# A change to a kernel

A Trainium2 kernel in raw Bass. Each change is traced through the code before it is run; then its result is given, and at the end why.

## The inputs

From the reference program:

~~~python
kernel_name = 'mk_recurrent_d1_jaxref_r4_da2846'
_drawn_inputs = setup_inputs
def setup_inputs(seed: int=0):
    np.random.seed(seed)
    _w = jnp.asarray
    def _L0_attn_setup():
        import jax, jax.numpy as jnp
        import numpy as np
        D_IN = 512
        D_OUT = 512
        NUM_HEADS = 16
        HEAD_DIM = D_OUT // NUM_HEADS
        BLOCK_SIZE = 512
        BATCH = 4
        key = jax.random.key(seed)
        k_x, k_q, k_k, k_v, k_o = jax.random.split(key, 5)
        scale = 1.0 / np.sqrt(D_IN)
        return {'x': jax.random.normal(k_x, (BATCH, BLOCK_SIZE, D_IN), dtype=jnp.float32), 'Wq': jax.random.normal(k_q, (D_OUT, D_IN), dtype=jnp.float32) * scale, 'Wk': jax.random.normal(k_k, (D_OUT, D_IN), dtype=jnp.float32) * scale, 'Wv': jax.random.normal(k_v, (D_OUT, D_IN), dtype=jnp.float32) * scale, 'Wo': jax.random.normal(k_o, (D_OUT, D_OUT), dtype=jnp.float32) * scale}
    _L0_attn_in = _L0_attn_setup()
    def _L0_ffn_setup():
        import jax, jax.numpy as jnp
        import numpy as np
        B, S, D, H = (4, 512, 512, 2048)
        def fwht(x):
            orig_shape = x.shape
            n = orig_shape[-1]
            x = x.reshape(-1, n)
            h = 1
            while h < n:
                xb = x.reshape(-1, n // (2 * h), 2, h)
                a = xb[:, :, 0, :]
                b = xb[:, :, 1, :]
                x = jnp.stack([a + b, a - b], axis=2).reshape(-1, n)
                h *= 2
            scale = jnp.asarray(1.0 / np.sqrt(n), dtype=x.dtype)
            return (x * scale).reshape(orig_shape)
        key = jax.random.key(seed)
        kx, k1, k2, k3 = jax.random.split(key, 4)
        x = jax.random.normal(kx, (B, S, D), dtype=jnp.float32)
        W1 = jax.random.normal(k1, (H, D), dtype=jnp.float32) * (1.0 / np.sqrt(D))
        W2 = jax.random.normal(k2, (D, H), dtype=jnp.float32) * (1.0 / np.sqrt(H))
        W3 = jax.random.normal(k3, (H, D), dtype=jnp.float32) * (1.0 / np.sqrt(D))
        return {'x': x, 'W1': W1, 'W2': W2, 'W3': W3}
    _L0_ffn_in = _L0_ffn_setup()
    _d = {'L0_attn_x': _L0_attn_in['x'], 'L0_attn_Wq': _L0_attn_in['Wq'], 'L0_attn_Wk': _L0_attn_in['Wk'], 'L0_attn_Wv': _L0_attn_in['Wv'], 'L0_attn_Wo': _L0_attn_in['Wo'], 'L0_ffn_W1': _L0_ffn_in['W1'], 'L0_ffn_W2': _L0_ffn_in['W2'], 'L0_ffn_W3': _L0_ffn_in['W3']}
    _x0 = _d['L0_attn_x']
    _d['L0_attn_x'] = jax.random.normal(jax.random.fold_in(jax.random.key(seed), 1), (2, 1024, 512), dtype=_x0.dtype)
    del _x0
    return _d
def setup_inputs(seed=0):
    import zlib
    import numpy as np
    out = dict(_drawn_inputs(seed))
    spreads = {}
    factors = {}
    for name, (base, spread) in spreads.items():
        noise = np.random.default_rng([zlib.crc32(name.encode()), seed]).standard_normal(out[name].shape)
        drawn = base * np.exp(spread * noise) if base else spread * noise
        out[name] = jnp.asarray(drawn.astype(out[name].dtype))
    for name, factor in factors.items():
        out[name] = (out[name] * factor).astype(out[name].dtype)
    return out
~~~

## The kernel

This version passes the check below. Parts that the changes do not touch are left out, as marked.

~~~python
import concourse.bass as bass
from concourse import mybir
from contextlib import ExitStack
import itertools
F32 = mybir.dt.float32
F32R = mybir.dt.float32r
F16 = mybir.dt.float16
BF16 = mybir.dt.bfloat16
ALU = mybir.AluOpType
ACT = mybir.ActivationFunctionType
AX = mybir.AxisListType
P = 128
B, S, D = 2, 1024, 512
HID = 2048
NH, DH = 16, 32
KT = D // P
JT = HID // P
NT = S // P
W = 512
NC = S // W
TPC = W // P
SCALE = float(DH) ** -0.5
EPS = 1e-5
ONES_AFTER = [3, 4, 5]
X_TOP = 2048.0
W2_SCALE = 0.5 * float(HID) ** -0.5
MASKED = -1e38
VC = 66
VN = 2 * DH + 1
STACK = 3 * DH
STACK_LOADS = 3 * 16
QK_STORES = 2 * 16
STEPS = [(c, k) for c in range(NC) for k in range(TPC * (c + 1))]
NS = len(STEPS)
MAX_ORDER = [7, 0, 5, 1, 6, 2, 4, 3]
NE = 4
SLOTS = NH * NS
DRAIN = 6
CT_AT = 0
FFN_PRE = 8
MAX_AT = [-3, -2, -1, 0, 1, 3, 4, 5]
FIRST_MAX_AT = [None, None, 0, 1, 2, 3, 4, 5]
MT_AT = 7
V_TOP = 1024.0
LOWEST = -3e38
CTX_AT = [7, 10, 15]
COPY_AT = [8, 4]
SQUARES_AT = 11
SCALE_AT, HIGH_AT = [1, 2], [2, 3]
WO_AT = [1, 2, 7, 9]
WV_ABS_AFTER = {5: (0, 1), 6: (2, 3)}
BOUND_AFTER = 9
WV_AT = {10: (0, 1), 11: (2, 3)}
MAX_BEFORE = {1: [0], 2: [1, 2], 3: [3, 4], 4: [5, 6], 5: [7]}
MT_BEFORE = 7
NB = 4
GROUPS = 4
LAST_SLAB_AT = 4
GMM = 3 * KT
FFN_SHARE = [4, 5, 4, 3, 5, 3, 4, 4, 4, 3, 5, 4]
X_PARTS = [(0, 1), (1, 2), (2, 3), (3, 4), (4, 6), (6, 8)]
XT_AFTER = {4: (4,), 5: (5,), 6: (6, 7)}
X16_AFTER = {2: (0,), 3: (1,), 4: (2, 3), 7: (6, 7), 8: (4,), 9: (5,)}
X16_ORDER = [t for g in sorted(X16_AFTER) for t in X16_AFTER[g]]
SCAN_AFTER = {10: (1,), 13: (2, 3)}
SQUARES_AFTER = {8: (0,), 13: (1,)}
SQUARES_OF_V = {4: (2,), 5: (3,)}
SCAN_FIRST, SCAN_GROUP = 4, 2
SPLIT_WK_AFTER, ROOT_AFTER = 1, 2
BUSY_FIRST, BUSY_LAST = 42, 6
STATS_AT = [(0, 1), (1, 1)]
NORM_AT = [(1, 0), (2, 0)]
FFN_ALL = NH * GROUPS * GMM
def ffn_upto(g):
    even, last = SLOTS - NS, SLOTS + 2
    if g < even:
        return FFN_PRE + (g + 1) // NS * GROUPS * GMM + sum(FFN_SHARE[:(g + 1) % NS])
    done = FFN_PRE + even * GROUPS * GMM // NS
    return min(FFN_ALL, done + (FFN_ALL - done) * (g + 1 - even) // (last + 1 - even))
def ffn_slot(i):
    return next(g for g in range(-1, SLOTS + DRAIN) if ffn_upto(g) > i)
def build(nc, x, wq, wk, wv, wo, w1w3, w2, hadamard, out):
    qk_parts = nc.dram_tensor("qk_parts", [4, D, S], F32R, kind="Internal").ap()
    w2b_dram = nc.dram_tensor("w2_butterflied", [JT, P, D], F32, kind="Internal").ap()
    g_dram = nc.dram_tensor("w2_transformed", [2, P, JT, D], F32R, kind="Internal").ap()
    ctx = ExitStack()
    with ctx:
        def sb(name, shape, dt, stack=ctx):
            return stack.enter_context(nc.sbuf_tensor(name, shape, dt))
        def bank(name, banks=1):
            return ctx.enter_context(nc.psum_tensor(name, [P, banks, W], F32))
        def sem(name):
            return ctx.enter_context(nc.semaphore(name))
# ... lines 94 to 117 left out
        with ExitStack() as r:
            qk_st = [sb(f"qk_st{i}", [P, 2, S], F32R, r) for i in (1, 2)]
        wo_hi = sb("wo_hi", [P, KT, D], F32R)
        wo_lo = sb("wo_lo", [P, KT, D], F32R)
        with ExitStack() as r:
            widths = [min(W, (c + 1) * W - k * P) for c, k in STEPS]
# ... lines 124 to 155 left out
        g_hi, g_lo = [sb("g_hi0", [P, JT // 2, D], F32R)], [sb("g_lo0", [P, JT // 2, D], F32R)]
        ct_hi = [sb(f"ct_hi{i}", [P, KT, P], F32R) for i in range(2)]
        ct_lo = [sb(f"ct_lo{i}", [P, KT, P], F32R) for i in range(2)]
        g_hi.append(sb("g_hi1", [P, JT // 2, D], F32R))
        g_lo.append(sb("g_lo1", [P, JT // 2, D], F32R))
# ... lines 161 to 164 left out
        F = [bank("f0"), bank("f1")]
        SB = [bank("s0"), bank("s1")]
        M = bank("m", 2)
        X = bank("xs")
        O = bank("o")
# ... lines 170 to 200 left out
        ffn_ps, tanh_done, gate_done, hidden_done = (
            sem(n) for n in ("ffn_ps", "tanh_done", "gate_done", "hidden_done"))
        ct_ps, ct_hi_done, ct_lo_done, attn_ps, attn_done = (
            sem(n) for n in ("ct_ps", "ct_hi_done", "ct_lo_done", "attn_ps", "attn_done"))
        w2_hi, w2_lo = ([v[:].rearrange("p k c -> p (k c)")[:, i * D:(i + 1) * D] for i in range(2)]
                        for v in (h_hi[1], h_lo[1]))
# ... lines 207 to 219 left out
        NQ = 2 * KT
        def split_no(b, i):
            return b * NQ + i
        raw = [*stage, w13[:, 0, :], w13[:, 1, :]]
        def weights_loaded(b, i):
            return (b * len(range(i % 5, NQ, 5)) + i // 5 + 1) * 16
        def begin_at_one(e, *counters):
            for s in counters:
                e.sem_inc(s, 1)
        def after(e, s, count):
            if count > 0:
                e.wait_ge(s, count)
        ENGINES = 5
        def end_phase(e, n):
            e.drain().then_inc(phase_done, 1)
            e.wait_ge(phase_done, ENGINES * n)
        QK_GROUPS = ([(c, m, o) for c in range(NC - 1) for m in range(2) for o in range(KT)]
                     + [(NC - 1, m, o) for o in range(KT) for m in range(2)])
        NQK = len(QK_GROUPS)
        NG = NQK + NT
        FIRST_HEAD_GROUP = NQK - 2 * KT + 1
        FIRST_STACK = FIRST_HEAD_GROUP + 2
        def group_bank(g):
            return (F[0], O if g < NQK else SB[0], X if g < NQK else O, F[1])[g % 4][:, 0, :]
        def xt_bank(t):
            return (SB[0][:, 0, :], SB[1][:, 0, :], M[:, 0, :], M[:, 1, :])[t % 4]
        def w13_sum_bank(n):
            return X[:, 0, W - len(scan_groups[n]):W]
        scan_groups = [range(1), range(1, SCAN_FIRST)] + [range(t, t + SCAN_GROUP) for t in range(SCAN_FIRST, NH, SCAN_GROUP)]
        SUM_PLAN = {-1: 1, **{scan_groups[n][-1] - SCAN_FIRST + 1: n for n in range(2, len(scan_groups))}}
        def scan_tile(t):
            if t < SCAN_FIRST:
                return (w13[:], stages[:, 0:2, :], wv_raw[:, 0:2, :], wv_raw[:, 2:4, :])[t]
            return scan[:]
        def tiles_of(n):
            return slice(scan_groups[n][0], scan_groups[n][-1] + 1)
        def scale_steps(t):
            return 5 * next(n + 1 for n, tiles in enumerate(scan_groups) if t in tiles)
        def x16_no(b, t):
            return b * NT + X16_ORDER.index(t) + 1
        def score_cols(c, k):
            need, end = max(c * W, k * P), (c + 1) * W
            return min(need, end - 2 * P), need, end
        def max_parts(t):
            half = (t + 1) * P // 2
            if t >= TPC:
                return M[:].rearrange("p b w -> p (b w)")[:, W - half:W + half], [(0, half), (half, 2 * half)]
            return X[:, 0, 0:(t + 1) * P], [(0, (t + 1) * P)]
        def masked_by_matmul(n):
            return 0 < n < NH
        def ct_bank(t):
            return (X[:, 0, :], M[:, 1, :])[t] if t < 2 else SB[t % 2][:, 0, :]
        def had_bank(a):
            return (X, O)[a % 2][:, 0, :]
        def diagonal(s):
            c, k = STEPS[s]
            return k - c * TPC if k >= c * TPC else None
        def stacks_loaded(n):
            b, j = divmod(n, NH)
            return (b * len(range(j % 3, NH, 3)) + j // 3 + 1) * STACK_LOADS
        def load_stack(sp, n):
            for part, of in enumerate((slice(0, 3, 2), slice(0, 4, 3), slice(1, 3))):
                sp.dma_start(qk_st[n % NH % 3][part * DH:(part + 1) * DH].bitcast(F32),
                             qk_parts[of, n % NH * DH:(n % NH + 1) * DH, :].rearrange("w d s -> d w s").bitcast(F32)
                             ).then_inc(stack_in[n % NH % 3], 16)
        def masks_before(n, s):
            return n * NT + sum(diagonal(i) is not None for i in range(s))
        def hidden_part(n, c):
            return hidden[:, n % NH:n % NH + 1, c * W:(c + 1) * W]
        def max_slots(j):
            return [max(0, at + NS * (j - 1)) for at in MAX_AT] if j > 1 else FIRST_MAX_AT
        MAX_PLAN = {}
        for j in range(1, NH):
            for r, at in enumerate(max_slots(j)):
                if at is not None:
                    MAX_PLAN.setdefault(at, []).append((j, r))
        CTX_PLAN = {}
        for q in range(0, SLOTS, TPC):
            at = min(q // NS * NS + CTX_AT[q % NS // TPC], SLOTS + 2)
            CTX_PLAN.setdefault(at, []).append((q, q + TPC))
        MT_PLAN = {NS * (j - 1) + MT_AT: j for j in range(1, NH)}
        WO_PLAN = {SLOTS - NS + at: kt for kt, at in enumerate(WO_AT)}
        GROUP_PLAN = {}
# ... lines 303 to 307 left out
        def _(sp):
            begin_at_one(sp, *y_stored)
            def load_weight(b, i):
                if i >= 5:
                    sp.wait_ge(split_lo, split_no(b, i) - 4)
                sp.dma_start(raw[i % 5], (wq, wk)[i // KT][i % KT * P:(i % KT + 1) * P, :]
                             ).then_inc(weight_in[i % 5], 16)
            def load_first(b):
                xv = x[b].rearrange("(t p) d -> p t d", p=P)
                def load_part(i):
                    at = slice(*X_PARTS[i])
                    sp.dma_start(xb[:, at, :], xv[:, at, :]).then_inc(x_loaded[i], 16)
# ... lines 320 to 328 left out
            def load_slab(s):
                if s >= 2:
                    sp.wait_ge(wht_stored, (s - 1) * 16)
                sp.dma_start(wht_in[s % 2][:], w2[:, :, s * P:(s + 1) * P].rearrange("a p d -> p a d")
                             ).then_inc(wht_loaded[s % 2], 16)
            def store_slab(s):
                sp.wait_ge(wht_step, (s + 1) * 16)
                sp.dma_start(w2b_dram[:, :, s * P:(s + 1) * P].rearrange("a p d -> p a d"), wht_in[s % 2][:]
                             ).then_inc(wht_stored, 16)
            SLABS = {9: (store_slab, 0), 12: (load_slab, 2), 15: (store_slab, 1)}
            def project(b):
                for i in range(5 if b == 0 else NQ - 1, NQ):
                    load_weight(b, i)
                if b > 0:
# ... lines 343 to 371 left out
            def scan_w13(t):
                if t > SCAN_FIRST:
                    sp.wait_ge(w13_sum, t)
                elif t == 1:
                    sp.wait_ge(split_lo, NQ)
                elif t == 2:
                    sp.wait_ge(wv_lo_done, KT)
                sp.dma_start(scan_tile(t), w1w3[t]).then_inc(scan_in[t % 3], 16)
            def load_w13(n):
                after(sp, w13_lo_done, 4 * n)
                after(sp, wo_lo_done, n // NH * KT)
                if n % NH == 0:
                    sp.wait_ge(split_lo, split_no(n // NH, 5))
                sp.dma_start(w13[:], w1w3[n % NH]).then_inc(w13_in, 16)
            def store_maxima(n):
                sp.wait_ge(m_lo_done, n + 1)
                for row, part in ((STACK, m_hi), (STACK + 1, m_lo)):
                    sp.dma_start(q_st[n % NH % 3][row:row + 1, :].rearrange("o (t p) -> o t p", p=P).bitcast(F32),
                                 part[:].bitcast(F32)).then_inc(m_in, 16)
            def heads(b):
# ... lines 392 to 408 left out
                for half in range(2):
                    after(sp, wo_lo_done, b * KT + 2 * half if half else 0)
                    sp.dma_start(w13[:], wo[half * 2 * P:(half + 1) * 2 * P, :].rearrange("(k p) d -> p k d", p=P)
                                 ).then_inc(wo_in, 16)
# ... lines 413 to 420 left out
            def load_w2b(a):
                sp.dma_start(raw[a % 5], w2b_dram[a]).then_inc(w2_in[a % 5], 16)
            def tail(b):
                if b == 0:
                    for a in range(0, JT, 2):
# ... lines 426 to 430 left out
                        for part, src in ((0, g_hi), (1, g_lo)):
                            sp.dma_start(g_dram[part, :, a:a + 2, :].bitcast(F32), src[half][:, at:at + 2, :].bitcast(F32)
                                         ).then_inc(g_stored, 16)
                else:
                    sp.wait_ge(g_stored, JT * 16)
                    sp.wait_ge(pv_done, B * NH * NS)
# ... lines 437 to 441 left out
                def load_x(t, i):
                    sp.dma_start(x_in[i][:], x[b, bass.ds(t * P, P), :]).then_inc(x_again[i], 16)
                def store_y(tp, i):
                    sp.wait_ge(y_done[i], tp + (b * NT // 2 + 1))
                    sp.dma_start(out[b, bass.ds((tp * 2 + i) * P, P), :], y[i][:]).then_inc(y_stored[i], 16)
# ... lines 447 to 473 left out
        def _(pool):
# ... lines 475 to 485 left out
            def slab_step(s, st, half, part):
                if s == D // P - 1:
                    src, dst = (wht_in[1], wht_in[0]) if st % 2 == 0 else (wht_in[0], wht_in[1])
                elif s == 2 and st >= 2:
                    src, dst = (wht_in[0], wht_in[1]) if st % 2 == 0 else (wht_in[1], wht_in[0])
                else:
                    src, dst = (wht_in[s % 2], wht_mid) if st % 2 == 0 else (wht_mid, wht_in[s % 2])
                h = 1 << st
                sv = src[:].rearrange("p (g two h) d -> p g two (h d)", two=2, h=h)
# ... lines 495 to 504 left out
                if n > 1:
                    at = (slice(None), slice(part * n // 2, (part + 1) * n // 2))
                    o, a, c = dv[at][:, :, half, :], sv[at][:, :, 0, :], sv[at][:, :, 1, :]
                else:
                    at = slice(part * h * P // 2, (part + 1) * h * P // 2)
                    o, a, c = dv[:, :, half, at], sv[:, :, 0, at], sv[:, :, 1, at]
                pool.tensor_tensor(o, a, c, ALU.subtract if half else ALU.add).then_inc(wht_step, 1)
            def transform_slab(s, stages=4):
                for st in range(stages):
                    for half in range(2):
                        for part in range(2):
                            slab_step(s, st, half, part)
            def mask(q):
                pool.wait_ge(exp_done, q + 1)
                pool.sem_inc(mask_begun, 1)
                e = expd[q % NE][:, 0:P]
                pool.affine_select(out=e, in_=e, compare_op=ALU.is_ge, fill=0.0, base=0, pattern=[[1, P]],
                                   channel_multiplier=-1).then_inc(mask_done, 1)
            def w13_low(n, piece):
                pool.wait_ge(w13_hi_done, 2 * n + piece // 2 + 1)
                at = (slice(None), piece // 2, slice(piece % 2 * (D // 2), (piece % 2 + 1) * (D // 2)))
                pool.wait_ge(w13_scaled, 2 * n + piece // 2 + 1)
                pool.tensor_tensor(w13_lo[n % 2][at], w13[at], w13_hi[n % 2][at], ALU.subtract
                                   ).then_inc(w13_lo_done, 1)
            def combine(n, c):
                pool.wait_ge(o_copied, n * NC + c + 1)
                pool.tensor_tensor(o_sb[c][:, :, 0:DH], o_sb[c][:, :, 0:DH], o_sb[c][:, :, DH:2 * DH], ALU.add
                                   ).then_inc(sum_done, 1)
                pool.wait_ge(rden_done, n * NC + c + 1)
                pool.wait_ge(sum_done, n * NC + c + 1)
                j = n % NH
                pool.tensor_tensor(ctx_nat[:, c * TPC:(c + 1) * TPC, j * DH:(j + 1) * DH], o_sb[c][:, :, 0:DH],
                                   rden[c][:].unsqueeze(2).broadcast_to([P, TPC, DH]), ALU.mult
                                   ).then_inc(ctx_done, 1)
            late = iter([(st, half, part) for st in range(2, 4) for half in range(2) for part in range(2)])
            def late_steps(count):
                for st, half, part in itertools.islice(late, count):
                    slab_step(2, st, half, part)
# ... lines 543 to 582 left out
        def _(act):
            def split_weight(b, i):
                act.wait_ge(weight_in[i % 5], weights_loaded(b, i))
                act.activation(w_hi[i // KT][:, i % KT, :], raw[i % 5], ACT.Copy).then_inc(split_hi, 1)
            def split_wv(b, kt):
                act.wait_ge(wv_scaled, b * KT + kt + 1)
                act.activation(w_hi[2][:, kt, :], wv_raw[:, kt, :], ACT.Copy).then_inc(wv_hi_done, 1)
            def root(b, half):
                c = slice(half * TPC, (half + 1) * TPC)
                act.wait_ge(var_done, 2 * b + half + 1)
                act.activation(std[:, c], var[:, c], ACT.Sqrt).then_inc(sqrt_done, 1)
            def xt(b, t):
                act.wait_ge(xt_ps, b * NT + t + 1)
                if b > 0 and t == 0:
                    act.wait_ge(h_used[0], 1 + b * NT)
                act.activation(xt_hi[:, :, t * P:(t + 1) * P], xt_bank(t).rearrange("p (k c) -> p k c", k=KT),
                               ACT.Copy).then_inc(xt_hi_done, 1)
            def x16(b, t):
                act.wait_ge(xt_lo_done, b * NT + t + 1)
                act.activation(x16_hi[:, :, t * P:(t + 1) * P], xt_bank(t).rearrange("p (k c) -> p k c", k=KT),
                               ACT.Copy, scale=X_TOP).then_inc(x16_hi_done, 1)
            def project(b):
                def qk(g):
                    act.wait_ge(proj_ps, b * NG + g + 1)
                    if b > 0 or g >= NB:
                        act.wait_ge(qk_stored[g % NB], (b * NQK + g) // NB * QK_STORES)
                    act.activation(qk_hi[g % NB][:], group_bank(g), ACT.Copy,
                                   scale=SCALE if QK_GROUPS[g][1] == 0 else 1.0).then_inc(proj_hi_done, 1)
                if b == 0:
                    root(b, 0)
# ... lines 613 to 652 left out
            def scale_w13(n, m):
                act.wait_ge(w13_in, (n + 1) * 16)
                if n < NH:
                    act.wait_ge(w13_scale_step, scale_steps(n))
                act.activation(w13[:, m, :], w13[:, m, :], ACT.Copy, scale=w13_scale[:, n % NH:n % NH + 1]
                               ).then_inc(w13_scaled, 1)
            def exp(q):
                c, k = STEPS[q % NS]
                start, need, end = score_cols(c, k)
                act.wait_ge(scores_ps, q + 1)
                after(act, p_lo_done, q - NE + 1)
                act.activation(expd[q % NE][:, 0:end - need], SB[q % 2][:, 0, need - start:end - start],
                               ACT.Exp).then_inc(exp_done, 1)
            def probs_hi(q):
                n, s = divmod(q, NS)
                _, need, end = score_cols(*STEPS[s])
                act.wait_ge(exp_done, q + 1)
                if diagonal(s) is not None:
                    act.wait_ge(mask_done, masks_before(n, s) + 1)
                after(act, pv_done, q - NS + 1)
                act.activation(p_hi[s][:], expd[q % NE][:, 0:end - need], ACT.Copy
                               ).then_inc(p_hi_done, 1)
            def copy_o(n, c):
                act.wait_ge(pv_done, n * NS + (NS if c else TPC))
                after(act, ctx_done, (n - 1) * NC + c + 1)
                act.activation(o_sb[c][:], O[:, 0, 0:TPC * VN].rearrange("p (t v) -> p t v", v=VN), ACT.Copy
                               ).then_inc(o_copied, 1)
            def tanh(n, c):
                act.wait_ge(ffn_ps, n * GROUPS + 2 * c + 1)
                if n == 3 * KT and c == 0:
                    act.wait_ge(wht_step, D // P * 16)
                if n == 3 * KT + 2 and c == 0:
                    act.wait_ge(wht_stored, D // P * 16)
                after(act, w13_scale_step, scale_steps(n) if n < NH else 0)
                act.activation(hidden_part(n, c), F[0][:], ACT.Tanh, scale=w13_half[:, n % NH:n % NH + 1]).then_inc(tanh_done, 1)
            def w13_squares(n):
                if n == 0:
                    act.wait_ge(w13_in, 16)
                else:
                    act.wait_ge(scan_in[n % 3], (n + 2) // 3 * 16)
                act.wait_ge(ssq_ready, 1)
                act.activation(scan_tile(n) if n else w13_hi[0][:], scan_tile(n), ACT.Square,
                               accum_out=w13_ssq[:, n:n + 1]).then_inc(w13_sum, 1)
            def w13_high(n, m):
                after(act, ffn_ps, (n - 1) * GROUPS)
                act.wait_ge(w13_scaled, 2 * n + m + 1)
                act.activation(w13_hi[n % 2][:, m, :], w13[:, m, :], ACT.Copy).then_inc(w13_hi_done, 1)
            def maxima_hi(n):
                act.wait_ge(mt_ps, n + 1)
                if n - 1 in SUM_PLAN:
                    act.wait_ge(w13_sum_ps, SUM_PLAN[n - 1] + 1)
                after(act, m_in, n * 32)
                act.activation(m_hi[:], X[0:NT, 0, 0:P], ACT.Copy, scale=-1.0).then_inc(m_hi_done, 1)
            def heads(b):
# ... lines 707 to 709 left out
                for i in range(NB):
                    act.wait_ge(qk_stored[i], (b + 1) * (NQK // NB) * QK_STORES)
                for g in range(SLOTS + DRAIN):
                    j, s = divmod(g, NS)
                    if s == COPY_AT[0] and j < NH:
                        copy_o(n0 + j, 0)
                    if s == COPY_AT[1] and j > 0:
                        copy_o(n0 + j - 1, 1)
                    if g < SLOTS:
                        exp(n0 * NS + g)
                    if 1 <= g <= SLOTS:
                        probs_hi(n0 * NS + g - 1)
                    for jf, c, m in GROUP_PLAN.get(g - 1, []):
# ... lines 723 to 731 left out
                    if g - 1 in MT_PLAN:
                        maxima_hi(n0 + MT_PLAN[g - 1])
                    if 0 <= g - SLOTS - CT_AT - 1 < 2:
                        ct_high(b, g - SLOTS - CT_AT - 1)
            def ct_high(b, t):
                act.wait_ge(ct_ps, b * NT + t + 1)
                if t >= 2:
                    act.wait_ge(attn_ps, b * NT + t - 1)
                act.activation(ct_hi[t % 2][:], ct_bank(t).rearrange("p (k c) -> p k c", k=KT),
                               ACT.Copy).then_inc(ct_hi_done, 1)
            def tail(b):
                def hidden_hi(t, halves=(0, 1)):
                    for i in halves:
                        act.wait_ge(h_used[i], 1 + t + b * NT)
                        act.activation(h_hi[i][:], hidden[:, i * (JT // 2):(i + 1) * (JT // 2), bass.ds(t * P, P)],
                                       ACT.Copy).then_inc(h_hi_done[i], 1)
                def w2_high(a):
                    act.wait_ge(w2_in[a % 5], (a // 5 + 1) * 16)
                    if a >= 2:
                        act.wait_ge(had_ps, a - 1)
                    act.activation(w2_hi[a % 2], raw[a % 5], ACT.Copy).then_inc(w2_hi_done, 1)
                def attn_copy(t):
                    act.wait_ge(attn_ps, b * NT + t + 1)
                    act.activation(ctx_nat[:, t, :], M[:, t % 2, :], ACT.Copy).then_inc(attn_done, 1)
# ... lines 756 to 775 left out
                def gate(tp, i):
                    act.wait_ge(h_used[1], 1 + tp * 2 + (i + 1 + b * NT))
                    act.wait_ge(y_stored[i], 1 + (tp + b * NT // 2) * 16)
                    act.activation(y[i][:], F[i][:, 0, :], ACT.Tanh, scale=0.5).then_inc(silu_t, 1)
# ... lines 780 to 802 left out
        def _(dve):
            begin_at_one(dve, *silu_a)
            def split_weight(b, i):
                dve.wait_ge(split_hi, split_no(b, i) + 1)
                hi, lo = w_hi[i // KT], w_lo[i // KT]
                dve.tensor_tensor(lo[:, i % KT, :], raw[i % 5], hi[:, i % KT, :].bitcast(F32),
                                  ALU.subtract).then_inc(split_lo, 1)
            def wv_absolute(kt):
                if kt == 0:
                    dve.wait_ge(wv_in, 16)
                w = wv_raw[:, kt, :]
                dve.scalar_tensor_tensor(w_lo[2][:, kt, :], w, -1.0, w, ALU.mult, ALU.max).then_inc(wv_abs, 1)
            def scale_of_v(step):
                bits = v_scale[:].bitcast(mybir.dt.int32)
                if step == 0:
                    dve.wait_ge(bound_ps, KT)
                    dve.tensor_scalar(v_scale[:], M[:, 0, :], 1e-30, 2.0 / V_TOP, ALU.max, ALU.mult
                                      ).then_inc(v_scale_step, 1)
                elif step == 1:
                    dve.wait_ge(v_scale_step, 1)
                    dve.tensor_scalar(bits, bits, 0x7F800000, 0x7F800000, ALU.bitwise_and, ALU.bitwise_xor
                                      ).then_inc(v_scale_step, 1)
                else:
                    dve.wait_ge(unscale_ps, 1)
                    dve.reciprocal(v_unscale[:], M[:, 1, :].rearrange("p (k c) -> p k c", k=KT)[:, :, 0]
                                   ).then_inc(unscale_done, 1)
            def scale_wv(b, kt):
                dve.wait_ge(v_scale_step, 2)
                dve.wait_ge(wv_in, (b + 1) * 16)
                dve.tensor_tensor(wv_raw[:, kt, :], wv_raw[:, kt, :], v_scale[:], ALU.mult).then_inc(wv_scaled, 1)
            def split_wv(b, kt):
                dve.wait_ge(wv_hi_done, b * KT + kt + 1)
                dve.tensor_tensor(w_lo[2][:, kt, :], wv_raw[:, kt, :], w_hi[2][:, kt, :].bitcast(F32),
                                  ALU.subtract).then_inc(wv_lo_done, 1)
            def statistics(b, half):
                for t in range(half * TPC, (half + 1) * TPC):
                    for i, (first, _) in enumerate(X_PARTS):
                        if first == t:
                            dve.wait_ge(x_loaded[i], (b + 1) * 16)
                    dve.bn_stats(stats[:, t, :], xb[:, t, :]).then_inc(stats_done, 1)
# ... lines 843 to 862 left out
            def xt(b, t):
                dve.wait_ge(xt_hi_done, b * NT + t + 1)
                at = (slice(None), slice(None), slice(t * P, (t + 1) * P))
                dve.tensor_tensor(xt_lo[at], xt_bank(t).rearrange("p (k c) -> p k c", k=KT),
                                  xt_hi[at].bitcast(F32), ALU.subtract).then_inc(xt_lo_done, 1)
            def x16(b, t):
                dve.wait_ge(x16_hi_done, x16_no(b, t))
                at = (slice(None), slice(None), slice(t * P, (t + 1) * P))
                dve.scalar_tensor_tensor(x16_lo[at], xt_bank(t).rearrange("p (k c) -> p k c", k=KT), X_TOP,
                                         x16_hi[at], ALU.mult, ALU.subtract).then_inc(x16_lo_done, 1)
# ... lines 873 to 888 left out
            def project(b):
                def qk(g):
                    dve.wait_ge(proj_hi_done, b * NG + g + 1)
                    ps, hi = group_bank(g), qk_hi[g % NB][:].bitcast(F32)
                    dve.scalar_tensor_tensor(qk_lo[g % NB][:], ps, SCALE if QK_GROUPS[g][1] == 0 else 1.0, hi,
                                             ALU.mult, ALU.subtract).then_inc(proj_lo_done, 1)
                if b == 0:
# ... lines 896 to 959 left out
            def maxima_lo(n):
                dve.wait_ge(m_hi_done, n + 1)
                dve.scalar_tensor_tensor(m_lo[:], X[0:NT, 0, 0:P], -1.0, m_hi[:].bitcast(F32), ALU.mult,
                                         ALU.subtract).then_inc(m_lo_done, 1)
            def probs_lo(q):
                s = q % NS
                _, need, end = score_cols(*STEPS[s])
                dve.wait_ge(p_hi_done, q + 1)
                dve.tensor_tensor(p_lo[s][:], expd[q % NE][:, 0:end - need], p_hi[s][:], ALU.subtract
                                  ).then_inc(p_lo_done, 1)
            def split_wo(b, kt):
                if kt == 0:
                    dve.wait_ge(scores_ps, (b * NH + NH - 1) * NS)
                dve.wait_ge(wo_in, (b * 2 + kt // 2 + 1) * 16)
                dve.tensor_scalar(wo_hi[:, kt, :], w13[:, kt % 2, :], v_unscale[:, kt:kt + 1], None, ALU.mult
                                  ).then_inc(wo_hi_done, 1)
                dve.wait_ge(wo_hi_done, b * KT + kt + 1)
                dve.scalar_tensor_tensor(wo_lo[:, kt, :], w13[:, kt % 2, :], v_unscale[:, kt:kt + 1],
                                         wo_hi[:, kt, :].bitcast(F32), ALU.mult, ALU.subtract
                                         ).then_inc(wo_lo_done, 1)
            def denominators(n, c):
                dve.wait_ge(o_copied, n * NC + c + 1)
                dve.reciprocal(rden[c][:], o_sb[c][:, :, 2 * DH]).then_inc(rden_done, 1)
            def gate(n, c):
                dve.wait_ge(tanh_done, n * NC + c + 1)
                dve.scalar_tensor_tensor(hidden_part(n, c), hidden_part(n, c), 1.0, F[0][:], ALU.add, ALU.mult
                                         ).then_inc(gate_done, 1)
            def hide(n, c):
                dve.wait_ge(gate_done, n * NC + c + 1)
                dve.wait_ge(ffn_ps, n * GROUPS + 2 * c + 2)
                after(dve, w13_scale_step, scale_steps(n) if n < NH else 0)
                dve.scalar_tensor_tensor(hidden_part(n, c), hidden_part(n, c), w13_unscale[:, n % NH:n % NH + 1],
                                         F[1][:], ALU.mult, ALU.mult).then_inc(hidden_done, 1)
            def heads(b):
                n0 = b * NH
                for g in range(SLOTS + DRAIN):
                    j, s = divmod(g, NS)
                    for jm, r in MAX_PLAN.get(g - 1, []):
                        maxima(n0 + jm, r)
                    if 1 <= g <= SLOTS:
                        probs_lo(n0 * NS + g - 1)
                    if s == COPY_AT[0] and j < NH:
# ... lines 1002 to 1004 left out
                    for jf, c, m in GROUP_PLAN.get(g - 1, []):
                        if m == 0:
                            gate(n0 + jf, c)
                        else:
                            hide(n0 + jf, c)
                    if g - 1 in WO_PLAN:
                        split_wo(b, WO_PLAN[g - 1])
                    if g - 1 in MT_PLAN:
                        maxima_lo(n0 + MT_PLAN[g - 1])
                        if b == 0 and MT_PLAN[g - 1] - 1 in SUM_PLAN:
                            scale_of_w13(SUM_PLAN[MT_PLAN[g - 1] - 1])
                    if 0 <= g - SLOTS - CT_AT - 1 < 2:
                        ct_low(b, g - SLOTS - CT_AT - 1)
            def ct_low(b, t):
                dve.wait_ge(ct_hi_done, b * NT + t + 1)
                dve.tensor_tensor(ct_lo[t % 2][:], ct_bank(t).rearrange("p (k c) -> p k c", k=KT),
                                  ct_hi[t % 2][:].bitcast(F32), ALU.subtract).then_inc(ct_lo_done, 1)
            def tail(b):
                def hidden_lo(t, halves=(0, 1)):
                    for i in halves:
                        dve.wait_ge(h_hi_done[i], t + (b * NT + 1))
                        dve.tensor_tensor(h_lo[i][:],
                                          hidden[:, i * (JT // 2):(i + 1) * (JT // 2), bass.ds(t * P, P)],
                                          h_hi[i][:].bitcast(F32), ALU.subtract).then_inc(h_lo_done[i], 1)
                def w2_low(a):
                    dve.wait_ge(w2_hi_done, a + 1)
                    if a >= 2:
                        dve.wait_ge(had_ps, a - 1)
                    dve.tensor_tensor(w2_lo[a % 2], raw[a % 5], w2_hi[a % 2].bitcast(F32), ALU.subtract
                                      ).then_inc(w2_lo_done, 1)
# ... lines 1035 to 1076 left out
                    for i in range(KT):
                        split_weight(b + 1, i)
                    for t in range(TPC):
                        xt(b + 1, t)
                finish(NT // 2 - 1, 1)
            dve.wait_ge(const_ready, 6)
            for b in range(B):
                project(b)
                heads(b)
                tail(b)
            end_phase(dve, 1)
        @block.tensor
        def _(pe):
            begin_at_one(pe, *h_used)
            def three(o, a_hi, a_lo, b_hi, b_lo, first, last):
                pe.matmul(o, a_hi, b_hi, start=first, stop=False)
                pe.matmul(o, a_hi, b_lo, start=False, stop=False)
                return pe.matmul(o, a_lo, b_hi, start=False, stop=last)
            def transpose_xn(b, t):
                pe.wait_ge(xn_done, b * NT + t + 1)
                if t >= 4:
                    pe.wait_ge(x16_lo_done, x16_no(b, t - 4))
                for kt in range(KT):
                    mm = pe.transpose(xt_bank(t)[:, kt * P:(kt + 1) * P], xb[:, t, kt * P:(kt + 1) * P],
                                      ident[:])
                mm.then_inc(xt_ps, 1)
            def keep_busy(times):
                for _ in range(times):
                    pe.transpose(F[1][:, 0, 0:P], ident[:], ident[:])
            def project(b):
                def first_groups():
                    def products(g, p):
                        r = QK_GROUPS[g][2]
                        w, v = (w_hi, w_hi, w_lo)[p][0], (xt_hi, xt_lo, xt_hi)[p]
                        for kt in range(KT):
                            if g == 0 and p == 0:
                                pe.wait_ge(split_hi, split_no(b, kt) + 1)
                            if g == 0 and p == 2:
                                pe.wait_ge(split_lo, split_no(b, kt) + 1)
                            mm = pe.matmul(group_bank(g), w[:, kt, r * P:(r + 1) * P], v[:, kt, 0:W],
                                           start=p == 0 and kt == 0, stop=p == 2 and kt == KT - 1)
                        return mm
                    if b > 0:
                        pe.wait_ge(silu_a[0], 1 + b * (NT // 2))
                    pe.wait_ge(xt_hi_done, b * NT + TPC)
                    products(0, 0)
                    pe.wait_ge(xt_lo_done, b * NT + TPC)
                    products(0, 1)
                    products(1, 0)
                    products(1, 1)
                    products(0, 2).then_inc(proj_ps, 1)
                    products(1, 2).then_inc(proj_ps, 1)
                def group(g):
                    if g >= 4:
                        pe.wait_ge(proj_lo_done, b * NG + g - 3)
                    elif b > 0 and g == 3:
                        pe.wait_ge(silu_a[1], 1 + b * (NT // 2))
                    o = group_bank(g)
                    if g < NQK:
                        c, m, r = QK_GROUPS[g]
                        pe.wait_ge(xt_lo_done, b * NT + (c + 1) * TPC)
                        pe.wait_ge(split_lo, split_no(b, (m + 1) * KT))
                    else:
                        t, m = g - NQK, 2
                        pe.wait_ge(wv_lo_done, (b + 1) * KT)
                    for kt in range(KT):
                        if g < NQK:
                            a = [w[m][:, kt, r * P:(r + 1) * P] for w in (w_hi, w_lo)]
                            v = [xt[:, kt, c * W:(c + 1) * W] for xt in (xt_hi, xt_lo)]
                        else:
                            a = [xt[:, kt, t * P:(t + 1) * P] for xt in (xt_hi, xt_lo)]
                            v = [w[m][:, kt, :] for w in (w_hi, w_lo)]
                        mm = three(o, *a, *v, kt == 0, kt == KT - 1)
                    mm.then_inc(proj_ps, 1)
                if b == 0:
                    keep_busy(BUSY_FIRST)
                    for t in range(TPC):
                        transpose_xn(b, t)
                    keep_busy(BUSY_LAST)
                first_groups()
                for g in range(2, NG):
                    if g - NQK in MAX_BEFORE:
                        pe.wait_ge(proj_lo_done, b * NG + NQK)
                        pe.wait_ge(unscale_done, 1)
                        for r in MAX_BEFORE[g - NQK]:
                            maxima(b * NH, r)
                    if g - NQK == MT_BEFORE:
                        transpose_maxima(b * NH)
                        if b == 0:
                            sum_of_squares(1)
                    group(g)
                    for t in XT_AFTER.get(g, ()):
                        transpose_xn(b, t)
                    if b == 0 and g == BOUND_AFTER:
                        bound_of_v()
                    if b == 0 and g == 3 * KT:
                        transpose_v_scale()
                    if b == 0 and g == NQK:
                        pe.wait_ge(proj_lo_done, NQK - 1)
                        sum_of_squares(0)
                for r in range(FIRST_MAX_AT.count(None)):
                    maxima(b * NH + 1, r)
                pe.wait_ge(proj_lo_done, (b + 1) * NG - 3)
                ffn(b * NH, 0, FFN_PRE)
            def bound_of_v():
                pe.wait_ge(ones_ready, 2)
                pe.wait_ge(xt_lo_done, NT)
                pe.wait_ge(x16_lo_done, x16_no(0, 6))
                for kt in range(KT):
                    pe.wait_ge(wv_abs, kt + 1)
                    pe.matmul(M[:, 0, :], ones_r[:], w_lo[2][:, kt, :], start=kt == 0, stop=kt == KT - 1
                              ).then_inc(bound_ps, 1)
            def transpose_v_scale():
                pe.wait_ge(v_scale_step, 2)
                pe.wait_ge(x16_lo_done, x16_no(0, 7))
                for kt in range(KT):
                    mm = pe.transpose(M[:, 1, kt * P:(kt + 1) * P], v_scale[:, kt * P:(kt + 1) * P], ident[:])
                mm.then_inc(unscale_ps, 1)
            def sum_of_squares(n):
                pe.wait_ge(w13_sum, scan_groups[n][-1] + 1)
                pe.matmul(w13_sum_bank(n), ones_r[:].bitcast(F32), w13_ssq[:, tiles_of(n)], start=True, stop=True
                          ).then_inc(w13_sum_ps, 1)
            def maxima(n, r):
                t, q, k = MAX_ORDER[r], q_st[n % NH % 3], k_st[n % NH % 3]
                if r == 0:
                    pe.wait_ge(stack_in[n % NH % 3], stacks_loaded(n))
                if r == 1:
                    after(pe, m_lo_done, n)
                else:
                    after(pe, max_done, n * NT + r - 1)
                if r == 1 and n == 0:
                    pe.wait_ge(w13_scale_step, 1)
                if r == 1 and n - 2 in SUM_PLAN:
                    pe.wait_ge(w13_scale_step, 5 * SUM_PLAN[n - 2] + 1)
                bank, parts = max_parts(t) if t else (X[:, 0, 0:2 * P], [(0, 2 * P)])
                for at, end in parts:
                    mm = pe.matmul(bank[:, at:end], q[0:STACK, t * P:(t + 1) * P], k[0:STACK, at:end],
                                   start=True, stop=True)
                if masked_by_matmul(n):
                    mm = pe.matmul(bank[:, t * P:(t + 1) * P], ident_b[:], causal[:, S - P:S], start=False, stop=True,
                                   skip_group_check=True)
                mm.then_inc(max_ps, 1)
            def transpose_maxima(n):
                pe.wait_ge(max_done, (n + 1) * NT)
                pe.transpose(X[0:NT, 0, 0:P], mx[n % 2][:], ident[:]).then_inc(mt_ps, 1)
            def scores(q):
                n, s = divmod(q, NS)
                c, k = STEPS[s]
                start, _, end = score_cols(c, k)
                if s == 0:
                    pe.wait_ge(m_in, (n + 1) * 32)
                after(pe, exp_done, q - 1)
                pe.matmul(SB[q % 2][:, 0, 0:end - start], k_st[n % NH % 3][0:STACK + 2, k * P:(k + 1) * P],
                          q_st[n % NH % 3][0:STACK + 2, start:end], start=True, stop=True).then_inc(scores_ps, 1)
            def context(q):
                n, s = divmod(q, NS)
                c, k = STEPS[s]
                _, need, end = score_cols(c, k)
                if s == 0 and n % NH == 0:
                    pe.wait_ge(proj_lo_done, (n // NH + 1) * NG)
                if k == 0:
                    after(pe, o_copied, n * NC + c)
                pe.wait_ge(p_lo_done, q + 1)
                v = vparts[:, k, n % NH, 0:VN]
                for t in range(need // P, end // P):
                    at = t * P - need
                    first = (t - c * TPC) * VN
                    pe.matmul(O[:, 0, first:first + VN], p_hi[s][:, at:at + P], v, start=k == 0 and t == c * TPC, stop=False,
                              skip_group_check=True)
                    mm = pe.matmul(O[:, 0, first + DH:first + VN], p_lo[s][:, at:at + P], v[:, DH:VN], start=False,
                                   stop=t == k,
                                   skip_group_check=True)
                mm.then_inc(pv_done, 1)
            def ffn(n, first, end):
                for i in range(first, end):
                    g, k = divmod(i, GMM)
                    c, m = divmod(g, 2)
                    kt, p = divmod(k, 3)
                    if i == 0:
                        pe.wait_ge(w13_lo_done, 4 * (n + 1))
                    if g == 1 and k == 0 and n % NH == 0:
                        pe.wait_ge(proj_lo_done, (n // NH + 1) * NG)
                    if k == 0:
                        after(pe, hidden_done if m else gate_done, n * NC + c)
                    w = (w13_hi, w13_hi, w13_lo)[p][n % 2][:, m, kt * P:(kt + 1) * P]
                    v = (x16_hi, x16_lo, x16_hi)[p][:, kt, c * W:(c + 1) * W]
                    mm = pe.matmul(F[m][:, 0, :], w, v, start=k == 0, stop=k == GMM - 1)
                    if k == GMM - 1:
                        mm.then_inc(ffn_ps, 1)
            def heads(b):
                n0 = b * NH
                pe.wait_ge(ones_ready, 4 * (b + 1) + 1)
                pe.wait_ge(proj_lo_done, (b + 1) * NG - 2)
                def some_ffn(at, upto):
                    while at < upto:
                        j, i = divmod(at, GROUPS * GMM)
                        end = min(GROUPS * GMM, i + upto - at)
                        ffn(n0 + j, i, end)
                        at += end - i
                for g in range(SLOTS + DRAIN):
                    if g < SLOTS and g % 2 == 0:
                        scores(n0 * NS + g)
                        scores(n0 * NS + g + 1)
                    at = ffn_upto(g - 1)
                    kept = 1 if (g in CTX_PLAN or b == 0 and g in MAX_PLAN) and g < SLOTS else 0
                    some_ffn(at, ffn_upto(g) - kept)
                    for jm, r in MAX_PLAN.get(g, []):
                        maxima(n0 + jm, r)
                    for first, end in CTX_PLAN.get(g, []):
                        for q in range(first, end):
                            context(n0 * NS + q)
                    if g in MT_PLAN:
                        transpose_maxima(n0 + MT_PLAN[g])
                        if b == 0 and MT_PLAN[g] - 1 in SUM_PLAN:
                            sum_of_squares(SUM_PLAN[MT_PLAN[g] - 1])
                    some_ffn(ffn_upto(g) - kept, ffn_upto(g))
                    if g == SLOTS + CT_AT:
                        pe.wait_ge(ctx_done, (n0 + NH - 1) * NC + 1)
                        pe.wait_ge(max_done, (n0 + NH) * NT)
                        pe.wait_ge(m_lo_done, n0 + NH)
                        for t in range(2):
                            transpose_ctx(b, t)
            def transpose_ctx(b, t):
                if t == 2:
                    pe.wait_ge(exp_done, (b + 1) * NH * NS)
                if t >= 4:
                    pe.wait_ge(ct_lo_done, b * NT + t - 1)
                if t == TPC:
                    pe.wait_ge(ctx_done, (b + 1) * NH * NC)
                for kt in range(KT):
                    mm = pe.transpose(ct_bank(t)[:, kt * P:(kt + 1) * P],
                                      ctx_nat[:, t, kt * P:(kt + 1) * P], ident[:])
                mm.then_inc(ct_ps, 1)
            def tail(b):
                def hadamard_128(a):
                    if a == 0:
                        pe.wait_ge(had_ready, 1)
                    if a == 1:
                        pe.wait_ge(o_copied, NH * NC)
                    pe.wait_ge(w2_lo_done, a + 1)
                    if a >= 2:
                        pe.wait_ge(g_lo_done, a - 1)
                    pe.matmul(had_bank(a), had_r[:], w2_hi[a % 2], start=True, stop=False)
                    pe.matmul(had_bank(a), had_r[:], w2_lo[a % 2], start=False, stop=True
                              ).then_inc(had_ps, 1)
                def attention_out(t):
                    if t == 0:
                        pe.wait_ge(wo_lo_done, (b + 1) * KT)
                    pe.wait_ge(ct_lo_done, b * NT + t + 1)
                    if t >= 2:
                        pe.wait_ge(attn_done, b * NT + t - 1)
                    for kt in range(KT):
                        mm = three(M[:, t % 2, :], ct_hi[t % 2][:, kt, :], ct_lo[t % 2][:, kt, :],
                                   wo_hi[:, kt, :], wo_lo[:, kt, :], kt == 0, kt == KT - 1)
                    mm.then_inc(attn_ps, 1)
                for t in range(NT):
                    attention_out(t)
                    if t + 2 < NT:
                        transpose_ctx(b, t + 2)
                    if b == 0:
                        hadamard_128(2 * t)
                        hadamard_128(2 * t + 1)
                def down(tp, i):
                    t = tp * 2 + i
                    pe.wait_ge(silu_a[i], 1 + tp + b * NT // 2)
                    for h in range(2):
                        pe.wait_ge(h_lo_done[h], t + (b * NT + 1))
                        if b == 0 and t == 0:
                            pe.wait_ge(g_lo_done, (h + 1) * (JT // 2))
                        if b > 0 and t == 0:
                            pe.wait_ge(g_in[h], 32)
                        for k in range(JT // 2):
                            j = h * (JT // 2) + k
                            mm = three(F[i][:, 0, :], h_hi[h][:, k, :], h_lo[h][:, k, :], g_hi[h][:, k, :],
                                       g_lo[h][:, k, :], j == 0, j == JT - 1)
                        mm.then_inc(h_used[h], 1)
                pe.wait_ge(hidden_done, (b + 1) * NH * NC)
                for tp in range(NT // 2):
                    for i in range(2):
                        if b + 1 < B and tp * 2 + i == NT - 1:
                            pe.wait_ge(attn_done, (b + 1) * NT)
                            for t in range(TPC):
                                transpose_xn(b + 1, t)
                        down(tp, i)
            pe.wait_ge(const_ready, 6)
            for b in range(B):
                project(b)
                heads(b)
                tail(b)
            end_phase(pe, 1)
def kernel(L0_attn_x, L0_attn_Wq, L0_attn_Wk, L0_attn_Wv, L0_attn_Wo, L0_ffn_W1, L0_ffn_W2, L0_ffn_W3):
    import numpy as np
    import concourse.bacc as bacc
    from concourse.bass_utils import run_bass_kernel_spmd
    def tiles(w):
        w = np.asarray(w).reshape(JT, P, KT, P)
        return np.ascontiguousarray(w.transpose(0, 3, 2, 1)).reshape(JT, P, D)
    sylvester = np.ones((1, 1), np.float32)
    while sylvester.shape[0] < P:
        sylvester = np.block([[sylvester, sylvester], [sylvester, -sylvester]])
    arrays = {
        "x": np.ascontiguousarray(L0_attn_x),
        "wq": np.ascontiguousarray(np.asarray(L0_attn_Wq).T),
        "wk": np.ascontiguousarray(np.asarray(L0_attn_Wk).T),
        "wv": np.ascontiguousarray(np.asarray(L0_attn_Wv).T),
        "wo": np.ascontiguousarray(np.asarray(L0_attn_Wo).T),
        "w1w3": np.ascontiguousarray(np.stack([tiles(L0_ffn_W1), tiles(L0_ffn_W3)], axis=2)),
        "w2": np.ascontiguousarray(np.asarray(L0_ffn_W2).T).reshape(JT, P, D),
        "hadamard": np.ascontiguousarray(sylvester),
    }
    nc = bacc.Bacc("TRN2", target_bir_lowering=False, num_devices=1)
    args = [nc.dram_tensor(n, a.shape, mybir.dt.from_np(a.dtype), kind="ExternalInput").ap()
            for n, a in arrays.items()]
    out = nc.dram_tensor("out", (B, S, D), F32, kind="ExternalOutput").ap()
    build(nc, *args, out)
    r = run_bass_kernel_spmd(nc, [arrays], core_ids=[0])
    return r.results[0]["out"]
~~~

## The check

Each version is built for the chip and then run in the instruction-level simulator with its race detector on. The run must end, and the outputs must be finite and agree with the reference within bounds. A version can fail by a data race, a semaphore race, a deadlock, NaN or inf, wrong values, a read of memory that it has not written, or a refusal by the build. The simulator fills memory that was never written with NaN and refuses most reads of bytes that still belong to an earlier tile.

## Change 1, to the kernel above

~~~diff
--- before.py
+++ after.py
@@ -1274,9 +1274,11 @@
                         ffn(n0 + j, i, end)
                         at += end - i
                 for g in range(SLOTS + DRAIN):
-                    if g < SLOTS and g % 2 == 0:
+                    if g < SLOTS - 2 and g % 2 == 0:
                         scores(n0 * NS + g)
                         scores(n0 * NS + g + 1)
+                    elif SLOTS - 2 <= g < SLOTS:
+                        scores(n0 * NS + g)
                     at = ffn_upto(g - 1)
                     kept = 1 if (g in CTX_PLAN or b == 0 and g in MAX_PLAN) and g < SLOTS else 0
                     some_ffn(at, ffn_upto(g) - kept)
@@ -1322,12 +1324,17 @@
                 def attention_out(t):
                     if t == 0:
                         pe.wait_ge(wo_lo_done, (b + 1) * KT)
-                    pe.wait_ge(ct_lo_done, b * NT + t + 1)
+                    pe.wait_ge(ct_hi_done, b * NT + t + 1)
                     if t >= 2:
                         pe.wait_ge(attn_done, b * NT + t - 1)
                     for kt in range(KT):
-                        mm = three(M[:, t % 2, :], ct_hi[t % 2][:, kt, :], ct_lo[t % 2][:, kt, :],
-                                   wo_hi[:, kt, :], wo_lo[:, kt, :], kt == 0, kt == KT - 1)
+                        for w in (wo_hi, wo_lo):
+                            pe.matmul(M[:, t % 2, :], ct_hi[t % 2][:, kt, :], w[:, kt, :],
+                                      start=kt == 0 and w is wo_hi, stop=False)
+                    pe.wait_ge(ct_lo_done, b * NT + t + 1)
+                    for kt in range(KT):
+                        mm = pe.matmul(M[:, t % 2, :], ct_lo[t % 2][:, kt, :], wo_hi[:, kt, :],
+                                       start=False, stop=kt == KT - 1)
                     mm.then_inc(attn_ps, 1)
                 for t in range(NT):
                     attention_out(t)
~~~

### Trace

1. The diff, hunk by hunk.
   - Hunk A, PE `heads`: the pair `scores(g)`, `scores(g+1)` on even g is kept for `g < SLOTS - 2`. At the last two slots each call issues one `scores`. Touched: banks SB[0] and SB[1], `exp_done`, `scores_ps`, `q_st`, `k_st`.
   - Hunk B1, PE `attention_out`: the first wait becomes `ct_hi_done` at b*NT+t+1 instead of `ct_lo_done`.
   - Hunk B2: the `three` calls become eight matmuls of `ct_hi` against `wo_hi` and `wo_lo`, then a wait on `ct_lo_done`, then four matmuls of `ct_lo` against `wo_hi`. Touched: `M[:, t % 2, :]`, `ct_hi`, `ct_lo`, `attn_ps`.

2. Hunk A, counts. NC = 2 and TPC = 4, so STEPS has 4 + 8 = 12 entries, NS = 12 and SLOTS = 192. The pairs now run at g = 0, 2, ..., 188 and cover q up to 189. g = 190 issues 190 and g = 191 issues 191. Each q appears once and in order, so `scores_ps` still reaches 192 per batch.

3. Hunk A, ordering. Does slot 190 now contain PE work that needs scores(191)?
   - CTX_PLAN for the last head (q = 180, 184, 188) gives slots 187, 190 and min(195, 194) = 194. At g = 190 context(184..187) therefore precedes scores(191).
   - context(187) waits `p_lo_done` 188, which comes from exp(187). context(184) has k = 0 and waits `o_copied` n*NC+1, given by `copy_o(n0 + j, 0)` at ACT slot 188, before exp(188). None of these needs scores 191.
   - FFN: `even` = 180, `done` = 8 + 720 = 728, and 40 matmuls remain over 15 slots. `ffn_upto(189)` = 754 and `ffn_upto(190)` = 757. Index 756 starts group 63 (c = 1, m = 1), which waits for `hidden_done` of (15, 0). That follows group 61, whose last index 743 falls in slot 185. The lines filling GROUP_PLAN are left out, but the needed group ended five slots earlier.
   - No cycle forms.

4. Hunk A, buffers. scores(191) writes SB[1] after `after(pe, exp_done, q - 1)`, that is 190, so exp(189), the previous reader of SB[1], is complete. `expd` keeps its own wait on `p_lo_done`. `split_wo` needs only `scores_ps` = (b*16+15)*12, that is 180 for batch 0, reached before the changed slots. This hunk is closed.

5. Hunk B2, arithmetic and operands. Each kt gets hi×hi, hi×lo and lo×hi. `start` is true only for kt = 0 with `wo_hi`, and `stop` only on the last low product. The operands are the F32R tiles used before, with the same 128 by 512 output in one bank. No other group opens in that bank in between, since the twelve matmuls are consecutive on PE. The sums are the same apart from order.

6. Hunk B1, operand readiness. `ct_hi[t % 2]` is written by `ct_high(b, t)`, which increments `ct_hi_done` on completion. The new wait covers that read. `ct_lo` is read only after the retained `ct_lo_done` wait. Overwriting `ct_hi` for t >= 2 waits on `attn_ps` b*NT+t-1, which is incremented by the last low product of t-2. The operands are safe.

7. Hunk B1, the output bank. What else did the old early wait on `ct_lo_done` cover? `ct_low` reads more than `ct_hi`: its input is `ct_bank(t)` in PSUM. By `return (X[:, 0, :], M[:, 1, :])[t] if t < 2 else SB[t % 2][:, 0, :]`, the source of t = 0 is X, of t = 1 is `M[:, 1, :]`, and of later t is SB.
   - t = 0 writes M[:, 0, :]; `ct_low(0)` reads X. No overlap.
   - t = 1 writes `M[:, 1, :]`, the same bank that `ct_low(1)` reads with `dve.tensor_tensor(ct_lo[t % 2][:], ct_bank(t)...)`.
   - t = 2 to 7 write M, while `ct_low` reads SB. No overlap, and the `attn_done` wait protects M from the earlier `attn_copy`.
   The suspicion narrows to t = 1.

8. Batch 0, t = 1. PE waits for `ct_hi_done` 2, the very event on which `ct_low(1)` also starts. Does something earlier on PE close it? Between attention_out(0) and attention_out(1) come hadamard_128(0) and (1), which wait for `w2_lo_done` 1 and 2. Those increments are DVE work of `tail`, issued after `heads`, which contains `ct_low(1)`. The Trainium skill calls the VectorE queue strict FIFO, so this path gives batch 0 an order of sorts behind ct_low(1).

9. Batch 1, t = 1. The `if b == 0` skips both hadamard calls. PE runs attention_out(0), ending with a wait for `ct_lo_done` 8+0+1 = 9, which is `ct_low(0)` only. Then `transpose_ctx(1, 2)` waits for `exp_done` 2*16*12 = 384; its t is neither >= 4 nor TPC. Then attention_out(1) waits for `ct_hi_done` 10, has no `attn_done` wait because t < 2, and starts writing `M[:, 1, :]`.
   DVE's `ct_low(1, 1)` waits for the same `ct_hi_done` 10, then reads that bank and raises `ct_lo_done` to 10. PE waits for 10 only after its eight writes.

10. Is any other PE wait in batch 1 later in DVE order than ct_low(1)? DVE issues it in slot 194. context(188..191) on PE waits `p_lo_done` from DVE slot 192. FFN group 63 began in slot 190, and no later group starts. `wo_lo_done` comes from slots up to 190. `ctx_done` at `TPC` and `ct_lo_done` at t >= 4 come after attention_out(1) or (2). Nothing orders the read before the write.

11. Consequence. The first product of attention_out(1) has `start=True` and overwrites the transposed context that DVE still needs. The skill's PSUM page also says a TensorE write and a VectorE read of one bank and quadrant at the same time raise a collision, and that colliding reads return wrong data. The schedule may place the read earlier in time, but no semaphore enforces it.

12. Weighing. Hunk A closes, and the accumulation order closes. The moved `ct_lo_done` wait exposes bank M[:, 1] at t = 1 of batch 1, an unordered pair on every schedule. Wrong values would be only a possible result of it. The forecast is a data race reported between the PE write and the DVE read.

Verdict before the run: it fails with a data race (chance of passing: 4 in 100).

### Result

The version failed with a data race.

~~~text
PsumBankConflict: PSUM bank conflict (core 0): PE WRITE(m) and the earlier DVE READ(m) both use PSUM bank 5, partitions 0-31, and nothing orders them: the earlier instruction is DVE instruction #1329 and engine PE is only synchronized with DVE instructions through #1328.
Prior Instruction I-9096 : DVE TensorTensor wait:S[ct_hi_done]>=10 out=[dt.float32r@ct_lo1_set:[[512, 128], [1, 512]]] in=[dt.float32@m_set+512:[[1024, 128], [1, 512]], dt.float32@ct_hi1_set:[[512, 128], [1, 512]]] op=AluOpType.subtract  update:S[ct_lo_done]++1
Current Instruction I-16893 :  PE Matmult wait:S[ct_hi_done]>=10 out=[dt.float32@m_set+512:[[1024, 128], [1, 512]]] in=[dt.float32r@wo_hi_set:[[2048, 128], [1, 512]], dt.float32r@ct_hi1_set:[[512, 128], [1, 128]]] start_tensor_calc=True stop_tensor_calc=False tile_size=(128, 128) tile_position=(0, 0) 
~~~

## Trying a fix

Step 9 found it: batch 1's attention_out(1) write (I-16893) and ct_low(1, 1) read (I-9096) both wait only for ct_hi_done 10, on bank 5, M[:, 1, :]. The moved wait caused it. At t = 1 alone, ct_lo_done must precede the first write.

~~~diff
--- before.py
+++ after.py
@@ -1326,4 +1326,6 @@
                         pe.wait_ge(wo_lo_done, (b + 1) * KT)
                     pe.wait_ge(ct_hi_done, b * NT + t + 1)
+                    if t == 1:
+                        pe.wait_ge(ct_lo_done, b * NT + 2)
                     if t >= 2:
                         pe.wait_ge(attn_done, b * NT + t - 1)
~~~

The added wait, 2 or 10, is met by ct_low(1), which needs only ct_hi_done and nothing later on PE, so no cycle arises. At other t the low read uses X or SB, so the early high products stay. Counts and space are unchanged. The remaining risk is a second fault behind the first, in the split last scores pair or left-out lines; the printed waits show none. Chance of passing: 93 in 100.

The patched version passed the check.

The pass confirms that the wait at t = 1 orders PE's write behind the DVE read, a real cure; no chip ran it. It gives up the high products' overlap with `ct_low` at t = 1. The split `scores` pair passed along but was not tested alone. "Both wait only for ct_hi_done 10" fits the two instructions: PE also waited earlier for `ct_lo_done` 9 and `exp_done` 384, neither covering that read. The printed code shows no other place to mend.

## Why change 1 failed

The deciding rule is that a PE write and a DVE access to one PSUM bank in the same 32-partition quadrant must be ordered; the message applies it and the Trainium skill's PSUM page backs it. Before the change, the `ct_lo_done` wait stood ahead of all twelve matmuls.

A chip would be exposed to harm: by that page, overlapping accesses collide and colliding reads return wrong data, and a matmul landing first overwrites the context (not run).

The trace in hindsight. Step 7 found the shared bank, and steps 9 and 10 decided the case by showing that batch 1 loses the hadamard waits. The recounts agree: 754 and 757 for `ffn_upto`, slot 185 for index 743, slot 194 for `ct_low(1, 1)`, 384 for `exp_done`. Steps 3 and 8 touch left-out lines: GROUP_PLAN's filling, and the places in `tail` where `w2_low` is called. Step 8 needs only that `tail` follows `heads` on DVE, which is printed. The patched version keeps the change to `scores`, so the simulator accepts the hunk that steps 2 to 4 closed along with the repair.

To carry over. When a wait on a consumer's completion is moved past a matmul, check not only the tile that the consumer writes but also the PSUM bank that it reads. Do so for every tile index and every batch, since a wait inside `if b == 0` does not cover an access that the next batch makes anew.
